# Routed-row layout with one weight per copy, a four-deep metadata ring in the expert loop, and reordered expert matmuls with finer waits

A Trainium2 kernel in raw Bass, reviewed for correctness before it was run.

## The reference

~~~python
import numpy as np
import jax
import jax.numpy as jnp
def _softmax(x, axis=-1):
    return jax.nn.softmax(x, axis=axis)
def _gelu(x):
    return jax.nn.gelu(x, approximate=True)
def _silu(x):
    return jax.nn.silu(x)
def _sigmoid(x):
    return jax.nn.sigmoid(x)
def _layernorm(x, axis=-1, eps=1e-05):
    m = jnp.mean(x, axis=axis, keepdims=True)
    v = jnp.var(x, axis=axis, keepdims=True)
    return (x - m) / jnp.sqrt(v + eps)
def _scatter_add(tgt, idx, src, axis=0):
    return tgt.at[idx].add(src)
def _segment_sum(src, seg, n):
    return jax.ops.segment_sum(src, seg, n)
kernel_name = 'mk_adj_ffn_d1_adj_r2_10da6a'
def setup_inputs(seed: int=0):
    np.random.seed(seed)
    _w = jnp.asarray
    def _rec_inputs():
        import jax
        import jax.numpy as jnp
        _gk = jax.random.key(seed)
        x = -0.0002928 + 1 * jax.random.normal(jax.random.fold_in(_gk, 1), (128, 64, 128), jnp.float32)
        _a = jax.random.bernoulli(jax.random.fold_in(_gk, 2), 0.125, (64, 64))
        _a = jnp.logical_or(_a, jnp.swapaxes(_a, -1, -2))
        _a = jnp.logical_or(_a, jnp.eye(64, dtype=bool))
        adj = _a.astype(jnp.int32)
        return (x, adj)
    x, adj = _rec_inputs()
    def _L0_gnn_setup():
        import jax, jax.numpy as jnp
        import numpy as np
        ALPHA = 0.2
        key = jax.random.key(seed)
        k1, k2, k3, k4 = jax.random.split(key, 4)
        B, N, Din, Dout = (8, 1024, 128, 128)
        h = jax.random.normal(k1, (B, N, Din), dtype=jnp.float32)
        adj = jax.random.randint(k2, (N, N), 0, 2, dtype=jnp.int32)
        w_bound = float(np.sqrt(6.0 / (Din + Dout)))
        a_bound = float(np.sqrt(6.0 / (2 * Dout + 1)))
        W = jax.random.uniform(k3, (Din, Dout), dtype=jnp.float32, minval=-w_bound, maxval=w_bound)
        a = jax.random.uniform(k4, (2 * Dout, 1), dtype=jnp.float32, minval=-a_bound, maxval=a_bound)
        return {'h': h, 'adj': adj, 'W': W, 'a': a}
    _L0_gnn_all = _L0_gnn_setup()
    _L0_gnn_in = {k: v for k, v in _L0_gnn_all.items() if k in ('W', 'a')}
    del _L0_gnn_all
    def _L0_ffn_setup():
        import jax, jax.numpy as jnp
        import numpy as np
        B, S, D, H, E, K = (8, 4096, 128, 512, 8, 2)
        key = jax.random.key(seed)
        ks = jax.random.split(key, 7)
        s_in = 1.0 / np.sqrt(D)
        s_hid = 1.0 / np.sqrt(H)
        return {'x': jax.random.normal(ks[0], (B, S, D), dtype=jnp.float32), 'Wg': jax.random.uniform(ks[1], (E, D), jnp.float32, -s_in, s_in), 'bg': jax.random.uniform(ks[2], (E,), jnp.float32, -s_in, s_in), 'W1': jax.random.uniform(ks[3], (E, H, D), jnp.float32, -s_in, s_in), 'b1': jax.random.uniform(ks[4], (E, H), jnp.float32, -s_in, s_in), 'W2': jax.random.uniform(ks[5], (E, D, H), jnp.float32, -s_hid, s_hid), 'b2': jax.random.uniform(ks[6], (E, D), jnp.float32, -s_hid, s_hid)}
    _L0_ffn_all = _L0_ffn_setup()
    _L0_ffn_in = {k: v for k, v in _L0_ffn_all.items() if k in ('Wg', 'bg', 'W1', 'b1', 'W2', 'b2')}
    del _L0_ffn_all
    return {'x': x, 'adj': adj, 'L0_gnn_W': _L0_gnn_in['W'], 'L0_gnn_a': _L0_gnn_in['a'], 'L0_ffn_Wg': _L0_ffn_in['Wg'], 'L0_ffn_bg': _L0_ffn_in['bg'], 'L0_ffn_W1': _L0_ffn_in['W1'], 'L0_ffn_b1': _L0_ffn_in['b1'], 'L0_ffn_W2': _L0_ffn_in['W2'], 'L0_ffn_b2': _L0_ffn_in['b2']}
def reference(x, adj, L0_gnn_W, L0_gnn_a, L0_ffn_Wg, L0_ffn_bg, L0_ffn_W1, L0_ffn_b1, L0_ffn_W2, L0_ffn_b2):
    import jax
    import jax.numpy as jnp
    def _L0_gnn_ref(h, adj, W, a):
        import jax, jax.numpy as jnp
        import numpy as np
        ALPHA = 0.2
        Wh = jnp.matmul(h, W)
        D = W.shape[1]
        e_src = jnp.matmul(Wh, a[:D])
        e_dst = jnp.matmul(Wh, a[D:])
        e = e_src + jnp.swapaxes(e_dst, 1, 2)
        e = jnp.where(e > 0, e, ALPHA * e)
        mask = (adj > 0)[None, :, :]
        e = jnp.where(mask, e, -jnp.inf)
        alpha_w = jax.nn.softmax(e, axis=-1)
        h_prime = jnp.matmul(alpha_w, Wh)
        return jax.nn.elu(h_prime)
    def _L0_ffn_ref(x, Wg, bg, W1, b1, W2, b2):
        import jax, jax.numpy as jnp
        import numpy as np
        B, S, D, H, E, K = (8, 4096, 128, 512, 8, 2)
        gate_scores = jnp.einsum('bsd,ed->bse', x, Wg) + bg
        topk_scores, topk_idx = jax.lax.top_k(gate_scores, K)
        topk_probs = jax.nn.softmax(topk_scores, axis=-1)
        combine = jnp.sum(topk_probs[..., None] * jax.nn.one_hot(topk_idx, E, dtype=x.dtype), axis=-2)
        out = jnp.zeros_like(x)
        for e in range(E):
            h = jax.nn.relu(jnp.einsum('bsd,hd->bsh', x, W1[e]) + b1[e])
            y = jnp.einsum('bsh,dh->bsd', h, W2[e]) + b2[e]
            out = out + combine[..., e:e + 1] * y
        return out
    x = x + _L0_gnn_ref(_layernorm(x, axis=-1), adj, L0_gnn_W, L0_gnn_a)
    x = x + _L0_ffn_ref(_layernorm(x, axis=-1), L0_ffn_Wg, L0_ffn_bg, L0_ffn_W1, L0_ffn_b1, L0_ffn_W2, L0_ffn_b2)
    return x
_drawn_inputs = setup_inputs
def setup_inputs(seed=0):
    import zlib
    import numpy as np
    out = dict(_drawn_inputs(seed))
    spreads = {}
    factors = {'L0_ffn_b1': 4.006, 'L0_ffn_b2': 3.186}
    for name, (base, spread) in spreads.items():
        noise = np.random.default_rng([zlib.crc32(name.encode()), seed]).standard_normal(out[name].shape)
        drawn = base * np.exp(spread * noise) if base else spread * noise
        out[name] = jnp.asarray(drawn.astype(out[name].dtype))
    for name, factor in factors.items():
        out[name] = (out[name] * factor).astype(out[name].dtype)
    return out
~~~

## The kernel before

This version passed the check below.

Parts that the change does not touch are left out, as marked.

~~~python
import concourse.bass as bass
from concourse import mybir
from contextlib import ExitStack
F32 = mybir.dt.float32
F32R = mybir.dt.float32r
BF16 = mybir.dt.bfloat16
I32 = mybir.dt.int32
U32 = mybir.dt.uint32
ALU = mybir.AluOpType
ACT = mybir.ActivationFunctionType
AX = mybir.AxisListType.X
P = 128
NODES = 64
TOKENS = 128 * NODES
D = 128
H = 512
E = 8
SUB = 4
GROUP = SUB * P
GROUPS = TOKENS // GROUP
HC = H // P
ROW = D + E + 1
ID = D + E
CAP = TOKENS + GROUP
EPS = 1e-5
SLOPE = 0.2
STAGES = 5
MASKED = -1e30
FIRST = 1
C_IDENT = 0
C_BEFORE = C_IDENT + P
C_EXPERT = C_BEFORE + P
C_BASE = C_EXPERT + 2 * SUB * E
C_TOKEN = C_BASE + SUB * E
C_PAD = C_TOKEN + SUB
C_END = C_PAD + SUB
def shape_constants(np):
    c = np.zeros((P, C_END), np.float32)
    c[:, C_IDENT:C_IDENT + P] = np.eye(P)
    c[:, C_BEFORE:C_BEFORE + P] = np.triu(np.ones((P, P)), 1)
    c[:, C_EXPERT:C_BASE] = np.tile(np.arange(E), 2 * SUB)
    c[:, C_BASE:C_TOKEN] = np.tile(np.arange(E) * CAP, SUB)
    c[:, C_TOKEN:C_PAD] = np.arange(SUB)[None, :] * P + np.arange(P)[:, None] - GROUP
    c[:, C_PAD:C_END] = TOKENS + np.arange(P)[:, None] * SUB + np.arange(SUB)[None, :]
    return c
def gnn_moe_kernel(nc, x, adj, w, wt, a, wg_t, bg, w1_t, b1_t, w2_t, b2_t, consts, out):
    ctx = ExitStack()
    with ctx:
        def sb(name, shape, dt=F32):
            return ctx.enter_context(nc.sbuf_tensor(name, shape, dt))
        def sem(name):
            return ctx.enter_context(nc.semaphore(name))
        slots = nc.dram_tensor("expert_slots", [E * CAP, ROW], F32, kind="Internal").ap()
# ... lines 54 to 96 left out
        psum_row = sb("psum_row", [P, SUB])
        prob_t = sb("prob_t", [P, SUB, P])
        inv_sum = sb("inv_sum", [P, SUB])
        hrelu = sb("hrelu", [P, SUB, D])
        hexp = sb("hexp", [P, SUB, D])
        u = sb("u", [P, SUB, D])
        xr = sb("xr", [P, SUB, D])
        x2 = [sb(f"x2_{q}", [P, SUB, D]) for q in range(2)]
        xn2 = [sb(f"xn2_{q}", [P, SUB, D]) for q in range(2)]
        rows = [sb(f"rows{q}", [P, SUB, ROW]) for q in range(2)]
        xn2_t = sb("xn2_t", [P, GROUP])
        logit = sb("logit", [P, SUB, E])
        top = sb("top", [P, SUB, 8])
        top_i = sb("top_i", [P, SUB, 8], U32)
        gap = sb("gap", [P, SUB])
        gap_e = sb("gap_e", [P, SUB])
        gap_1 = sb("gap_1", [P, SUB])
        top_f = sb("top_f", [P, 2, SUB])
        gate_p = sb("gate_p", [P, 2, SUB])
        chosen = sb("chosen", [P, 2, SUB, E])
        weighed = sb("weighed", [P, 2, SUB, E])
        chosen_b = sb("chosen_b", [P, SUB, E], BF16)
        seen_b = sb("seen_b", [P, SUB + 1, E], BF16)
        rank = sb("rank", [P, SUB, E])
        slot_p = sb("slot_p", [P, 2, SUB, E])
        slot_i = [sb(f"slot_i{q}", [P, 2 * SUB], I32) for q in range(2)]
        token_f = sb("token_f", [P, SUB])
        count_f = sb("count_f", [P, E])
        count_i = sb("count_i", [P, E], I32)
        blocks_f = sb("blocks_f", [P, E])
        blocks_i = sb("blocks_i", [P, E], I32)
        blocks_r = sb("blocks_r", [P, E])
        blocks_m = sb("blocks_m", [P, E])
        ones8 = sb("ones8", [P, E])
        until_f = sb("until_f", [P, E])
        until_i = sb("until_i", [P, E], I32)
        xs = sb("xs", [P, SUB, ROW])
        xh = sb("xh", [P, GROUP], F32R)
        xl = sb("xl", [P, GROUP], F32R)
        meta = sb("meta", [P, SUB, E + 1])
        wgt = sb("wgt", [P, 2, SUB])
        tid = sb("tid", [P, 2, SUB], I32)
        hr = x_all[:, 0:HC, :, :].rearrange("p c s d -> p c (s d)")
        hh = sb("hh", [P, HC, GROUP], F32R)
        hl = sb("hl", [P, HC, GROUP], F32R)
        yb = sb("yb", [P, GROUP])
        ys = [sb(f"ys{s}", [P, D]) for s in range(SUB)]
        ysi = [sb(f"ysi{s}", [P, 1], I32) for s in range(SUB)]
        bank = [ctx.enter_context(nc.psum_tensor(f"bank{n}", [P, 512], F32)) for n in range(8)]
        ps_t1, ps_z, ps_wh, ps_tp, ps_av, ps_t3, ps_route, ps_setup = bank
        ps_gate, ps_rank, ps_count = ps_route[:, 0:SUB * E], ps_setup[:, 0:SUB * E], ps_setup[:, 64:64 + E]
        ps_h = bank[0:4]
        ps_x, ps_y, ps_yt = bank[4:7]
        c_w = sem("c_w")
        c_wt = sem("c_wt")
# ... lines 152 to 203 left out
        top_ok = sem("top_ok")
        topi_ok = sem("topi_ok")
        gap_ok = sem("gap_ok")
        gape_ok = sem("gape_ok")
        gap1_ok = sem("gap1_ok")
        topf_ok = sem("topf_ok")
        p1_ok = sem("p1_ok")
        p2_ok = sem("p2_ok")
        chosen_ok = sem("chosen_ok")
        weighed_ok = sem("weighed_ok")
        chosenb_ok = sem("chosenb_ok")
        rowid_ok = sem("rowid_ok")
        rowx_ok = sem("rowx_ok")
        rowp_ok = sem("rowp_ok")
        seen_ok = sem("seen_ok")
        rank_ps = sem("rank_ps")
        rank_ok = sem("rank_ok")
        slotp_ok = sem("slotp_ok")
        token_ok = sem("token_ok")
        slot_ok = sem("slot_ok")
        count_ps = sem("count_ps")
        count_ok = sem("count_ok")
        blocks_ok = sem("blocks_ok")
        table_ok = sem("table_ok")
        pads_out = sem("pads_out")
        xs_in = sem("xs_in")
        xs_ps = sem("xs_ps")
        xh_ok = sem("xh_ok")
        xl_ok = sem("xl_ok")
        meta_ok = sem("meta_ok")
        own_ok = sem("own_ok")
        h_ps = sem("h_ps")
        r_ok = sem("r_ok")
        hh_even_ok = sem("hh_even_ok")
        hh_odd_ok = sem("hh_odd_ok")
        hl_ok = sem("hl_ok")
        y_ps = sem("y_ps")
        yb_ok = sem("yb_ok")
        yt_ps = sem("yt_ps")
        ys_ok = sem("ys_ok")
        dump_ok = sem("dump_ok")
        stood = sem("stood")
        x_in, rows_out, stored = ([sem(f"{n}{q}") for q in range(2)] for n in ("x_in", "rows_out", "stored"))
        added = [sem(f"added{t}") for t in range(SUB)]
        def tiles(ap):
            return ap[:, :].rearrange("p (t j) -> p t j", t=SUB)
        def later(n):
            return not isinstance(n, int) or n > 0
        def by_steps(eng, step):
            def at(t):
                step(t, [t - n if 0 <= t - n < GROUPS else None for n in range(STAGES)], t % 2, t // 2)
            for t in range(6):
                at(t)
# ... lines 257 to 267 left out
        def _(sp):
            sp.dma_start(a_sb[:, :], a).then_inc(c_a, 16)
            sp.dma_start(cst[:, :], consts).then_inc(c_cst, 16)
            sp.dma_start(x_all[:, 0, :, :], x_groups[0]).then_inc(x_in[0], 16)
            sp.dma_start(wt_sb[:, :], wt).then_inc(c_wt, 16)
# ... lines 273 to 279 left out
            with sp.Fori(1, GROUPS // 2) as m:
                for q in range(2):
                    sp.wait_ge(x_in[q], 16 * m)
                    sp.dma_start(x_all[:, bass.ds(2 * m + q, 1), :, :],
                                 x_groups[bass.ds(2 * m + q, 1)].rearrange("g p s d -> p g s d")).then_inc(x_in[q], 16)
            sp.dma_start(w1_raw[:, :, :], w1_t).then_inc(c_w1, 16)
            sp.dma_start(w2_raw[:, :, :, :], w2_t).then_inc(c_w2, 16)
# ... lines 287 to 303 left out
            for q in range(2):
                sp.wait_ge(rows_out[q], 16 * 2 * SUB * (GROUPS // 2))
            def load_block(first_row, i):
                sp.wait_ge(xs_ps, i + FIRST)
                sp.wait_ge(meta_ok, i + FIRST)
                sp.dma_start(xs[:, :, :], slots[bass.ds(first_row, GROUP), :].rearrange("(p s) r -> p s r", s=SUB)
                             ).then_inc(xs_in, 16)
# ... lines 311 to 318 left out
        def stand(pool, before):
            pool.wait_ge(stood, before + FIRST)
            nc.gpsimd.tensor_tensor(pool_scratch[:, :], minus_half[:, 0:1], minus_half[:, 0:1], ALU.add
                                    ).then_inc(stood, 1)
        @block.gpsimd
        def _(pool):
            nc.gpsimd.memset(adj_i[:, :], 0).then_inc(int_zeros, 1)
            nc.gpsimd.memset(minus_half[:, :], -0.5).then_inc(stood, FIRST)
            nc.gpsimd.memset(pad_rows[:, :, :], 0.0).then_inc(row_zeros, 1)
            pool.wait_ge(c_cst, 16)
            pool.wait_ge(row_zeros, 1)
            nc.gpsimd.tensor_copy(pad_rows[:, :, ID].bitcast(I32), cst[:, C_PAD:C_END]).then_inc(pads_ok, 1)
            def step(t, groups, q, m):
                g0, _, gx, _, gr = groups
                if g0 is not None or gx is not None:
                    pool.wait_ge(var_ok, t + 1)
                    if later(t - 2):
                        pool.wait_ge(xn2_ok, SUB * (t - 2))
                    nc.gpsimd.tensor_tensor(rstd[:, :], var_eps[:, :], minus_half[:, :], ALU.pow).then_inc(rstd_ok, 1)
                if gr is not None:
                    pool.wait_ge(slot_ok, gr + 1)
                    pool.wait_ge(rowx_ok, gr + 1)
                    stand(pool, gr)
                    for k in range(2):
                        for j in range(SUB):
                            nc.gpsimd.indirect_dma_start(
                                out=slots, out_offset=bass.IndirectOffsetOnAxis(
                                    ap=slot_i[q][:, k * SUB + j:k * SUB + j + 1], axis=0),
                                in_=rows[q][:, j, :], in_offset=None).then_inc(rows_out[q], 16)
            by_steps(pool, step)
            bounds = block_bounds(pool)
            for q in range(2):
                pool.wait_ge(stored[q], 16 * (GROUPS // 2))
            pool.wait_ge(dump_ok, 16)
            def add_rows(i, experts):
                for t in range(SUB):
                    if t % 2 == 0:
                        pool.wait_ge(ys_ok, 2 * (i + 1) + (FIRST + 1 + t // 2))
                        stand(pool, GROUPS + experts + 2 * (i + 1) + t // 2)
                    nc.gpsimd.indirect_dma_start(
                        out=out, out_offset=bass.IndirectOffsetOnAxis(ap=ysi[t][:, :], axis=0),
                        in_=ys[t][:, :], in_offset=None, compute_op=ALU.add).then_inc(added[t], 16)
            add_rows(-1, 0)
            for e in range(E):
                for t in range(SUB):
                    pool.wait_ge(added[t], bounds[e] * 16 + 16)
                stand(pool, GROUPS + e + 2 * (bounds[e] + 1))
                with pool.Fori(bounds[e], bounds[e + 1]) as i:
                    add_rows(i, e + 1)
            for t in range(SUB):
                pool.wait_ge(added[t], bounds[E] * 16 + 16)
        @block.scalar
        def _(act):
            act.wait_ge(c_cst, 16)
            nc.scalar.copy(act_scratch[:, :], cst[:, 0:1]).then_inc(yb_ok, FIRST)
            act.wait_ge(wa_ps, 1)
            nc.scalar.copy(w_a[:, :, :], ps_setup[:, 0:2 * P].rearrange("p (k j) -> p k j", k=2)).then_inc(wa_ok, 1)
            def step(t, groups, q, m):
                g0, g1, gx, gl, _ = groups
# ... lines 378 to 384 left out
                if gl is not None:
                    act.wait_ge(gap_ok, gl + 1)
                    nc.scalar.activation(gap_e[:, :], gap[:, :], ACT.Exp).then_inc(gape_ok, 1)
                if g1 is not None:
                    act.wait_ge(prob_ps, g1 + 1)
                    if later(g1):
                        act.wait_ge(av_ps, g1)
                    nc.scalar.copy(prob_t[:, :, :], tiles(ps_tp)).then_inc(prob_t_ok, 1)
                if g0 is not None:
                    act.wait_ge(xn1_ps, g0 + 1)
                    if later(g0):
                        act.wait_ge(wh_ps, g0)
                    nc.scalar.copy(xn1_t[:, :], ps_t1[:, :]).then_inc(xn1_t_ok, 1)
                if g1 is not None:
                    act.wait_ge(av_ps, g1 + 1)
# ... lines 400 to 409 left out
                if gx is not None:
                    act.wait_ge(shift_ok, gx + 1)
                    if later(gx - 1):
                        act.wait_ge(rowx_ok, gx - 1)
                    for j in range(SUB):
                        nc.scalar.activation(xn2[q][:, j, :], x2[q][:, j, :], ACT.Identity, bias=shift[:, j:j + 1],
                                             scale=rstd[:, SUB + j:SUB + j + 1]).then_inc(xn2_ok, 1)
                if g0 is not None:
                    act.wait_ge(z_ps, g0 + 1)
                    if later(g0):
                        act.wait_ge(score_ok, g0)
                    nc.scalar.copy(z[:, :, :], tiles(ps_z)).then_inc(z_ok, 1)
                if gx is not None:
                    act.wait_ge(xn2_ps, gx + 1)
                    if later(gx):
                        act.wait_ge(gate_ps, gx)
                    nc.scalar.copy(xn2_t[:, :], ps_t3[:, :]).then_inc(xn2_t_ok, 1)
                if g0 is not None:
                    act.wait_ge(wh_ps, g0 + 1)
                    nc.scalar.copy(wh[:, :, :], tiles(ps_wh)).then_inc(wh_ok, 1)
                if gl is not None:
                    if later(m + (q - 2)):
                        act.wait_ge(rows_out[1 - q], 16 * 2 * SUB * (m + (q - 2)))
                    nc.scalar.copy(rows[1 - q][:, :, 0:D], xn2[1 - q][:, :, :]).then_inc(rowx_ok, 1)
            by_steps(act, step)
            act.wait_ge(c_w1, 16)
            act.wait_ge(c_w2, 16)
            for e in range(E):
                nc.scalar.copy(w1_hi[:, e, :], w1_raw[:, e, :])
                nc.scalar.copy(w2_hi[:, e, :, :], w2_raw[:, e, :, :]).then_inc(hi_ok, 1)
            bounds = block_bounds(act)
            act.wait_ge(c_b1, 16)
            act.wait_ge(c_b2, 16)
            def round_x(i):
                act.wait_ge(xs_ps, i + FIRST + 1)
                nc.scalar.copy(xh[:, :], ps_x[:, :]).then_inc(xh_ok, 1)
            round_x(0)
            for e in range(E):
                with act.Fori(bounds[e], bounds[e + 1]) as i:
                    for c in range(HC):
                        act.wait_ge(h_ps, HC * i + (c + 1))
                        nc.scalar.activation(hr[:, c, :], ps_h[c][:, :], ACT.Relu, bias=b1_sb[:, e, c:c + 1]
                                             ).then_inc(r_ok, 1)
                        if c % 2:
                            nc.scalar.activation(hh[:, c, :], ps_h[c][:, :], ACT.Relu, bias=b1_sb[:, e, c:c + 1]
                                                 ).then_inc(hh_odd_ok, 1)
                    round_x(i + 1)
                    act.wait_ge(y_ps, i + 1)
                    nc.scalar.activation(yb[:, :], ps_y[:, :], ACT.Identity, bias=b2_sb[:, e:e + 1]
                                         ).then_inc(yb_ok, 1)
        @block.vector
        def _(dve):
            nc.vector.memset(ones_b[:, :], 1.0)
            nc.vector.memset(ones8[:, :], 1.0).then_inc(meta_ok, FIRST)
            nc.vector.memset(yb[:, :], 0.0).then_inc(ys_ok, FIRST)
            nc.vector.memset(wgt[:, :, :], 0.0).then_inc(own_ok, FIRST)
            nc.vector.memset(mv[:, :, :, :], 1.0)
            nc.vector.memset(seen_b[:, :, :], 0.0).then_inc(start_ok, 1)
            dve.wait_ge(c_cst, 16)
            nc.vector.tensor_copy(ident_b[:, :], ident)
            nc.vector.tensor_copy(before_b[:, :], cst[:, C_BEFORE:C_BEFORE + P])
            nc.vector.tensor_copy(token_f[:, :], cst[:, C_TOKEN:C_PAD])
            for k in range(2):
                nc.vector.tensor_copy(tid[:, k, :], cst[:, C_PAD:C_END])
            dve.wait_ge(start_ok, 1)
            dve.wait_ge(c_a, 16)
            for k in range(2):
                last = nc.vector.tensor_scalar(a_rep[:, k, :], ones_b[:, :], a_sb[:, k:k + 1], None, ALU.mult)
            last.then_inc(a_rep_ok, 1)
            dve.wait_ge(c_adj0, 16)
            dve.wait_ge(c_adj1, 16)
            for t in range(SUB):
                last = nc.vector.tensor_scalar(mask_b[:, t, :], adj_i[:, :], 0, MASKED, ALU.is_le, ALU.mult)
            last.then_inc(mask_ok, 1)
            def step(t, groups, q, m):
# ... lines 485 to 488 left out
                if gr is not None:
                    dve.wait_ge(rank_ps, gr + 1)
                    nc.vector.tensor_tensor(rank[:, :, :], ps_rank.rearrange("p (t e) -> p t e", t=SUB),
                                            cst[:, C_BASE:C_TOKEN].rearrange("p (t e) -> p t e", t=SUB), ALU.add
                                            ).then_inc(rank_ok, 1)
                if g0 is not None:
                    for j in range(SUB):
                        last = nc.vector.bn_stats(bn[:, 0, j, :], x_all[:, bass.ds(g0, 1), j, :].rearrange("p g d -> p (g d)"))
                    last.then_inc(stats1_ok, 1)
                if gx is not None:
# ... lines 499 to 509 left out
                if gx is not None:
                    dve.wait_ge(hexp_ok, gx + 1)
                    nc.vector.tensor_scalar(u[:, :, :], hexp[:, :, :], 1.0, -1.0, ALU.min, ALU.add).then_inc(u_ok, 1)
                if g0 is not None:
                    for j in range(SUB):
                        last = nc.vector.bn_aggr(mv[:, 0, j, :], bn[:, 0, j, :])
                    last.then_inc(aggr1_ok, 1)
                if gx is not None:
                    dve.wait_ge(u_ok, gx + 1)
                    if later(m - 1):
                        dve.wait_ge(stored[q], 16 * (m - 1))
                    nc.vector.tensor_tensor(x2[q][:, :, :], xr[:, :, :], u[:, :, :], ALU.add).then_inc(x2_ok, 1)
                if gr is not None:
                    dve.wait_ge(slotp_ok, gr + 1)
                    if later(m - 2):
                        dve.wait_ge(rows_out[q], 16 * 2 * SUB * (m - 2))
                    with nc.allow_low_precision(reason="one term of a sum is a slot's number, the others are zero"):
                        nc.vector.tensor_reduce(slot_i[q][:, :], slot_p[:, :, :, :].rearrange("p k t e -> p (k t) e"),
                                                AX, ALU.add).then_inc(slot_ok, 1)
                if gx is not None:
                    dve.wait_ge(x2_ok, gx + 1)
# ... lines 531 to 543 left out
                if gl is not None:
                    if later(gl):
                        dve.wait_ge(rowid_ok, gl)
                        dve.wait_ge(token_ok, gl)
                    nc.vector.tensor_scalar(token_f[:, :], token_f[:, :], float(GROUP), None, ALU.add).then_inc(token_ok, 1)
                if gx is not None:
                    for j in range(SUB):
                        last = nc.vector.bn_aggr(mv[:, 1, j, :], bn[:, 1, j, :])
                    last.then_inc(aggr2_ok, 1)
                if g1 is not None:
                    dve.wait_ge(max_ok, g1 + 1)
                    nc.vector.tensor_scalar(neg_max[:, :], smax[:, :], -1.0, None, ALU.mult).then_inc(neg_ok, 1)
                if normed:
                    if g0 is not None:
# ... lines 558 to 562 left out
                if gl is not None:
# ... lines 564 to 566 left out
                    nc.vector.tensor_tensor(logit[:, :, :], ps_gate.rearrange("p (t e) -> p t e", t=SUB),
                                            bg_sb[:, None, :].to_broadcast([P, SUB, E]), ALU.add).then_inc(logit_ok, 1)
                    dve.wait_ge(logit_ok, gl + 1)
                    if later(gl):
# ... lines 571 to 587 left out
                if g0 is not None:
# ... lines 589 to 591 left out
                    for j in range(SUB):
                        nc.vector.tensor_scalar(xn1[:, j, :], x_all[:, bass.ds(g0, 1), j, :].rearrange("p g d -> p (g d)"),
                                                mv[:, 0, j, 0:1], rstd[:, j:j + 1], ALU.subtract, ALU.mult
                                                ).then_inc(xn1_ok, 1)
                if gl is not None:
                    dve.wait_ge(chosen_ok, gl + 1)
                    nc.vector.tensor_tensor(chosen_b[:, :, :], chosen[:, 0, :, :], chosen[:, 1, :, :], ALU.add
                                            ).then_inc(chosenb_ok, 1)
                if gx is not None:
                    dve.wait_ge(rstd_ok, t + 1)
                    if later(gx):
                        dve.wait_ge(xn2_ok, SUB * gx)
                    nc.vector.scalar_tensor_tensor(shift[:, :], mv[:, 1, :, 0], -1.0, rstd[:, SUB:2 * SUB], ALU.mult, ALU.mult
                                                   ).then_inc(shift_ok, 1)
                if gl is not None:
                    dve.wait_ge(gape_ok, gl + 1)
                    nc.vector.tensor_scalar(gap_1[:, :], gap_e[:, :], 1.0, None, ALU.add).then_inc(gap1_ok, 1)
                    for j in range(SUB):
                        if j == 0:
                            dve.wait_ge(chosenb_ok, gl + 1)
                        dve.wait_ge(seen_ok, 5 * gl + (1 + j))
                        nc.vector.tensor_tensor(seen_b[:, j + 1, :], seen_b[:, j, :], chosen_b[:, j, :], ALU.add
                                                ).then_inc(seen_ok, 1)
                if gl is not None:
                    dve.wait_ge(gap1_ok, gl + 1)
                    nc.vector.reciprocal(gate_p[:, 0, :], gap_1[:, :]).then_inc(p1_ok, 1)
                if g1 is not None:
                    dve.wait_ge(exp_ok, SUB * g1 + SUB)
                    if later(g1):
                        dve.wait_ge(hexp_ok, g1)
                    nc.vector.reciprocal(inv_sum[:, :], psum_row[:, :]).then_inc(inv_ok, 1)
                if gl is not None:
                    dve.wait_ge(p1_ok, gl + 1)
                    nc.vector.tensor_tensor(gate_p[:, 1, :], gap_e[:, :], gate_p[:, 0, :], ALU.mult).then_inc(p2_ok, 1)
                    if later(m + (q - 2)):
                        dve.wait_ge(rows_out[1 - q], 16 * 2 * SUB * (m + (q - 2)))
                    dve.wait_ge(token_ok, gl + 1)
                    nc.vector.tensor_copy(rows[1 - q][:, :, ID].bitcast(I32), token_f[:, :]).then_inc(rowid_ok, 1)
                    dve.wait_ge(p2_ok, gl + 1)
                    nc.vector.tensor_tensor(weighed[:, :, :, :], chosen[:, :, :, :],
                                            gate_p[:, :, :, None].to_broadcast([P, 2, SUB, E]), ALU.mult
                                            ).then_inc(weighed_ok, 1)
                    dve.wait_ge(weighed_ok, gl + 1)
                    nc.vector.tensor_tensor(rows[1 - q][:, :, D:ID], weighed[:, 0, :, :], weighed[:, 1, :, :], ALU.add
                                            ).then_inc(rowp_ok, 1)
            by_steps(dve, step)
            dve.wait_ge(count_ps, 1)
            nc.vector.tensor_copy(count_f[:, :], ps_count).then_inc(count_ok, 1)
            dve.wait_ge(count_ok, 1)
            nc.vector.tensor_copy(count_i[:, :], count_f[:, :])
            nc.vector.tensor_scalar(blocks_f[:, :], count_f[:, :], float(GROUP - 1), 1.0 / GROUP, ALU.add, ALU.mult
                                    ).then_inc(blocks_ok, 1)
            dve.wait_ge(blocks_ok, 1)
            nc.vector.tensor_scalar(blocks_i[:, :], blocks_f[:, :], 0.5 - 0.5 / GROUP, None, ALU.subtract).then_inc(blocks_ok, 1)
# ... lines 646 to 649 left out
            dve.wait_ge(blocks_ok, 4)
            nc.vector.tensor_tensor_scan(until_f[:, :], ones8[:, :], blocks_m[:, :], 0.0, ALU.mult, ALU.add).then_inc(blocks_ok, 1)
            dve.wait_ge(blocks_ok, 5)
            nc.vector.tensor_copy(until_i[:, :], until_f[:, :]).then_inc(table_ok, 1)
            for e in range(E):
                dve.wait_ge(hi_ok, e + 1)
                nc.vector.tensor_tensor(w1_lo[:, e, :], w1_raw[:, e, :], w1_hi[:, e, :].bitcast(F32), ALU.subtract)
                nc.vector.tensor_tensor(w2_lo[:, e, :, :], w2_raw[:, e, :, :], w2_hi[:, e, :, :].bitcast(F32), ALU.subtract
                                        ).then_inc(lo_ok, 1)
            bounds = block_bounds(dve)
            def low_x(i):
                dve.wait_ge(xh_ok, i + 1)
                nc.vector.tensor_tensor(xl[:, :], ps_x[:, :], xh[:, :].bitcast(F32), ALU.subtract).then_inc(xl_ok, 1)
            def keep_meta(i):
                dve.wait_ge(xs_in, 16 * (i + 1))
                dve.wait_ge(own_ok, i + FIRST)
                nc.vector.tensor_copy(meta[:, :, :], xs[:, :, D:ROW]).then_inc(meta_ok, 1)
            def weigh(i):
                parity = (i + 2) & 1
                dve.wait_ge(yt_ps, i + 2)
                for pair in range(2):
                    for t in (2 * pair, 2 * pair + 1):
                        dve.wait_ge(added[t], 16 * (i + 1))
                        nc.vector.tensor_scalar(ys[t][:, :], ps_yt[:, t * D:(t + 1) * D],
                                                wgt[:, bass.ds(parity, 1), t], None, ALU.mult)
                        last = nc.vector.tensor_copy(ysi[t][:, :], tid[:, bass.ds(parity, 1), t])
                    last.then_inc(ys_ok, 1)
            keep_meta(0)
            low_x(0)
            for e in range(E):
                with dve.Fori(bounds[e], bounds[e + 1]) as i:
                    dve.wait_ge(meta_ok, i + FIRST + 1)
                    dve.wait_ge(ys_ok, 2 * i + FIRST)
                    nc.vector.tensor_copy(wgt[:, bass.ds(i & 1, 1), :], meta[:, :, e:e + 1].rearrange("p t k -> p k t"))
                    nc.vector.tensor_copy(tid[:, bass.ds(i & 1, 1), :],
                                          meta[:, :, E:E + 1].rearrange("p t k -> p k t").bitcast(I32)).then_inc(own_ok, 1)
                    for c in range(HC):
                        if c % 2 == 0:
                            dve.wait_ge(r_ok, HC * i + (c + 1))
                            nc.vector.tensor_copy(hh[:, c, :], hr[:, c, :]).then_inc(hh_even_ok, 1)
                        if c == 0:
                            keep_meta(i + 1)
                        if c % 2 == 0:
                            dve.wait_ge(hh_even_ok, HC // 2 * i + (c // 2 + 1))
                        else:
                            dve.wait_ge(hh_odd_ok, HC // 2 * i + (c // 2 + 1))
                        nc.vector.tensor_tensor(hl[:, c, :], hr[:, c, :], hh[:, c, :].bitcast(F32), ALU.subtract
                                                ).then_inc(hl_ok, 1)
                    low_x(i + 1)
                    weigh(i - 1)
            dve.wait_ge(own_ok, bounds[E] + FIRST)
            weigh(bounds[E] - 1)
        @block.tensor
        def _(pe):
            pe.wait_ge(c_cst, 16)
            pe.wait_ge(c_wt, 16)
            pe.wait_ge(a_rep_ok, 1)
            nc.tensor.matmul(ps_setup[:, 0:P], wt_sb[:, :], a_rep[:, 0, :], start=True, stop=True).then_inc(xs_ps, FIRST)
            nc.tensor.matmul(ps_setup[:, P:2 * P], wt_sb[:, :], a_rep[:, 1, :], start=True, stop=True).then_inc(wa_ps, 1)
            def step(t, groups, q, m):
                g0, g1, gx, gl, _ = groups
                if g1 is not None:
                    if later(g1):
                        pe.wait_ge(prob_t_ok, g1)
                    for j in range(SUB):
                        pe.wait_ge(exp_ok, SUB * g1 + (j + 1))
                        last = nc.tensor.transpose(tiles(ps_tp)[:, j, :], prob[:, j, :], ident)
                    last.then_inc(prob_ps, 1)
                if g0 is not None:
                    if later(g0):
                        pe.wait_ge(xn1_t_ok, g0)
                    for j in range(SUB):
# ... lines 722 to 732 left out
                if gl is not None:
# ... lines 734 to 736 left out
                    nc.tensor.matmul(ps_rank, before_b[:, :], chosen_b[:, :, :], start=True, stop=False)
                    nc.tensor.matmul(ps_rank, ones_b[:, :], seen_b[:, 0:SUB, :], start=False, stop=True).then_inc(rank_ps, 1)
                if g0 is not None:
                    pe.wait_ge(xn1_t_ok, g0 + 1)
# ... lines 741 to 767 left out
                if gx is not None:
# ... lines 769 to 773 left out
                    for j in range(SUB):
                        last = nc.tensor.matmul(ps_gate[:, j * E:(j + 1) * E], xn2_t[:, j * P:(j + 1) * P], wg_sb[:, :],
                                                start=True, stop=True)
                    last.then_inc(gate_ps, 1)
            by_steps(pe, step)
            pe.wait_ge(rank_ok, GROUPS)
            nc.tensor.matmul(ps_count, ones_b[:, :], seen_b[:, SUB, :], start=True, stop=True).then_inc(count_ps, 1)
            bounds = block_bounds(pe)
            def transpose_x(i):
                pe.wait_ge(xs_in, 16 * (i + 1))
                for t in range(SUB):
                    last = nc.tensor.transpose(ps_x[:, t * P:(t + 1) * P], xs[:, t, 0:D], ident)
                last.then_inc(xs_ps, 1)
            def transpose_y(i):
                pe.wait_ge(yb_ok, i + (FIRST + 1))
                pe.wait_ge(ys_ok, 2 * i + (2 + FIRST))
                for t in range(SUB):
                    last = nc.tensor.transpose(ps_yt[:, t * D:(t + 1) * D], yb[:, t * P:(t + 1) * P], ident)
                last.then_inc(yt_ps, 1)
            transpose_x(0)
            for e in range(E):
                pe.wait_ge(lo_ok, e + 1)
                with pe.Fori(bounds[e], bounds[e + 1]) as i:
                    pe.wait_ge(xl_ok, i + 1)
                    for c in range(HC):
                        chunk = slice(c * P, (c + 1) * P)
                        nc.tensor.matmul(ps_h[c][:, :], w1_hi[:, e, chunk], xh[:, :], start=True, stop=False)
                        nc.tensor.matmul(ps_h[c][:, :], w1_hi[:, e, chunk], xl[:, :], start=False, stop=False)
                        nc.tensor.matmul(ps_h[c][:, :], w1_lo[:, e, chunk], xh[:, :], start=False, stop=True
                                         ).then_inc(h_ps, 1)
                    transpose_x(i + 1)
                    transpose_y(i - 1)
                    for c in range(HC):
                        pe.wait_ge(hl_ok, HC * i + (c + 1))
                        nc.tensor.matmul(ps_y[:, :], w2_hi[:, e, c, :], hh[:, c, :], start=c == 0, stop=False)
                        nc.tensor.matmul(ps_y[:, :], w2_hi[:, e, c, :], hl[:, c, :], start=False, stop=False)
                        last = nc.tensor.matmul(ps_y[:, :], w2_lo[:, e, c, :], hh[:, c, :], start=False, stop=c == HC - 1)
                    last.then_inc(y_ps, 1)
            transpose_y(bounds[E] - 1)
def kernel(x, adj, L0_gnn_W, L0_gnn_a, L0_ffn_Wg, L0_ffn_bg, L0_ffn_W1, L0_ffn_b1, L0_ffn_W2, L0_ffn_b2):
    import numpy as np
    import concourse.bacc as bacc
    from concourse.bass_utils import run_bass_kernel_spmd
    def laid(v):
        return np.ascontiguousarray(v)
    w1, w2 = np.asarray(L0_ffn_W1), np.asarray(L0_ffn_W2)
    arrays = {
# ... lines 821 to 827 left out
        "w1_t": laid(w1.transpose(2, 0, 1)),
        "b1_t": laid(np.asarray(L0_ffn_b1).reshape(E, HC, P).transpose(2, 0, 1)),
        "w2_t": laid(w2.reshape(E, D, HC, P).transpose(3, 0, 2, 1)),
        "b2_t": laid(np.asarray(L0_ffn_b2).T),
        "consts": shape_constants(np),
    }
    nc = bacc.Bacc("TRN2", target_bir_lowering=False, num_devices=1)
    aps = {n: nc.dram_tensor(n, v.shape, mybir.dt.from_np(v.dtype), kind="ExternalInput").ap() for n, v in arrays.items()}
    out = nc.dram_tensor("out", (TOKENS + GROUP, D), F32, kind="ExternalOutput").ap()
# ... lines 837 to 840 left out
~~~

## The change

Each token's two scattered copies now carry their own gate weight and token id (`ROW = D + 2`). The eight-wide weight vector and the per-expert column pick in the expert loop go away. Weights and ids of loaded blocks are kept in a four-slot ring `meta`, which replaces `meta`, `wgt`, `tid` and the `own_ok` handshake. The tensor engine starts each block's matmuls as soon as the rounded high parts `xh` and `hh` exist, and takes the low-part products last.

~~~diff
--- before.py
+++ after.py
@@ -18,15 +18,16 @@
 SUB = 4
 GROUP = SUB * P
 GROUPS = TOKENS // GROUP
 HC = H // P
-ROW = D + E + 1
-ID = D + E
+WEIGHT, ID = D, D + 1
+ROW = D + 2
 CAP = TOKENS + GROUP
 EPS = 1e-5
 SLOPE = 0.2
 STAGES = 5
 MASKED = -1e30
+META = 4
 FIRST = 1
 C_IDENT = 0
 C_BEFORE = C_IDENT + P
 C_EXPERT = C_BEFORE + P
@@ -102,20 +103,18 @@
         u = sb("u", [P, SUB, D])
         xr = sb("xr", [P, SUB, D])
         x2 = [sb(f"x2_{q}", [P, SUB, D]) for q in range(2)]
         xn2 = [sb(f"xn2_{q}", [P, SUB, D]) for q in range(2)]
-        rows = [sb(f"rows{q}", [P, SUB, ROW]) for q in range(2)]
+        rows = [sb(f"rows{q}", [P, 2, SUB, ROW]) for q in range(2)]
         xn2_t = sb("xn2_t", [P, GROUP])
         logit = sb("logit", [P, SUB, E])
         top = sb("top", [P, SUB, 8])
         top_i = sb("top_i", [P, SUB, 8], U32)
         gap = sb("gap", [P, SUB])
         gap_e = sb("gap_e", [P, SUB])
         gap_1 = sb("gap_1", [P, SUB])
         top_f = sb("top_f", [P, 2, SUB])
-        gate_p = sb("gate_p", [P, 2, SUB])
         chosen = sb("chosen", [P, 2, SUB, E])
-        weighed = sb("weighed", [P, 2, SUB, E])
         chosen_b = sb("chosen_b", [P, SUB, E], BF16)
         seen_b = sb("seen_b", [P, SUB + 1, E], BF16)
         rank = sb("rank", [P, SUB, E])
         slot_p = sb("slot_p", [P, 2, SUB, E])
@@ -132,11 +131,9 @@
         until_i = sb("until_i", [P, E], I32)
         xs = sb("xs", [P, SUB, ROW])
         xh = sb("xh", [P, GROUP], F32R)
         xl = sb("xl", [P, GROUP], F32R)
-        meta = sb("meta", [P, SUB, E + 1])
-        wgt = sb("wgt", [P, 2, SUB])
-        tid = sb("tid", [P, 2, SUB], I32)
+        meta = sb("meta", [P, META, SUB, 2])
         hr = x_all[:, 0:HC, :, :].rearrange("p c s d -> p c (s d)")
         hh = sb("hh", [P, HC, GROUP], F32R)
         hl = sb("hl", [P, HC, GROUP], F32R)
         yb = sb("yb", [P, GROUP])
@@ -209,9 +206,8 @@
         topf_ok = sem("topf_ok")
         p1_ok = sem("p1_ok")
         p2_ok = sem("p2_ok")
         chosen_ok = sem("chosen_ok")
-        weighed_ok = sem("weighed_ok")
         chosenb_ok = sem("chosenb_ok")
         rowid_ok = sem("rowid_ok")
         rowx_ok = sem("rowx_ok")
         rowp_ok = sem("rowp_ok")
@@ -230,9 +226,8 @@
         xs_ps = sem("xs_ps")
         xh_ok = sem("xh_ok")
         xl_ok = sem("xl_ok")
         meta_ok = sem("meta_ok")
-        own_ok = sem("own_ok")
         h_ps = sem("h_ps")
         r_ok = sem("r_ok")
         hh_even_ok = sem("hh_even_ok")
         hh_odd_ok = sem("hh_odd_ok")
@@ -343,9 +338,9 @@
                         for j in range(SUB):
                             nc.gpsimd.indirect_dma_start(
                                 out=slots, out_offset=bass.IndirectOffsetOnAxis(
                                     ap=slot_i[q][:, k * SUB + j:k * SUB + j + 1], axis=0),
-                                in_=rows[q][:, j, :], in_offset=None).then_inc(rows_out[q], 16)
+                                in_=rows[q][:, k, j, :], in_offset=None).then_inc(rows_out[q], 16)
             by_steps(pool, step)
             bounds = block_bounds(pool)
             for q in range(2):
                 pool.wait_ge(stored[q], 16 * (GROUPS // 2))
@@ -429,9 +424,9 @@
                     nc.scalar.copy(wh[:, :, :], tiles(ps_wh)).then_inc(wh_ok, 1)
                 if gl is not None:
                     if later(m + (q - 2)):
                         act.wait_ge(rows_out[1 - q], 16 * 2 * SUB * (m + (q - 2)))
-                    nc.scalar.copy(rows[1 - q][:, :, 0:D], xn2[1 - q][:, :, :]).then_inc(rowx_ok, 1)
+                    nc.scalar.copy(rows[1 - q][:, :, :, 0:D], xn2[1 - q][:, None, :, :].to_broadcast([P, 2, SUB, D])).then_inc(rowx_ok, 1)
             by_steps(act, step)
             act.wait_ge(c_w1, 16)
             act.wait_ge(c_w2, 16)
             for e in range(E):
@@ -461,18 +456,17 @@
         def _(dve):
             nc.vector.memset(ones_b[:, :], 1.0)
             nc.vector.memset(ones8[:, :], 1.0).then_inc(meta_ok, FIRST)
             nc.vector.memset(yb[:, :], 0.0).then_inc(ys_ok, FIRST)
-            nc.vector.memset(wgt[:, :, :], 0.0).then_inc(own_ok, FIRST)
+            nc.vector.memset(meta[:, :, :, :], 0.0)
             nc.vector.memset(mv[:, :, :, :], 1.0)
             nc.vector.memset(seen_b[:, :, :], 0.0).then_inc(start_ok, 1)
             dve.wait_ge(c_cst, 16)
             nc.vector.tensor_copy(ident_b[:, :], ident)
             nc.vector.tensor_copy(before_b[:, :], cst[:, C_BEFORE:C_BEFORE + P])
             nc.vector.tensor_copy(token_f[:, :], cst[:, C_TOKEN:C_PAD])
-            for k in range(2):
-                nc.vector.tensor_copy(tid[:, k, :], cst[:, C_PAD:C_END])
             dve.wait_ge(start_ok, 1)
+            nc.vector.tensor_copy(meta[:, META - 1, :, 1].bitcast(I32), cst[:, C_PAD:C_END])
             dve.wait_ge(c_a, 16)
             for k in range(2):
                 last = nc.vector.tensor_scalar(a_rep[:, k, :], ones_b[:, :], a_sb[:, k:k + 1], None, ALU.mult)
             last.then_inc(a_rep_ok, 1)
@@ -612,29 +606,24 @@
                         dve.wait_ge(seen_ok, 5 * gl + (1 + j))
                         nc.vector.tensor_tensor(seen_b[:, j + 1, :], seen_b[:, j, :], chosen_b[:, j, :], ALU.add
                                                 ).then_inc(seen_ok, 1)
                 if gl is not None:
+                    if later(m + (q - 2)):
+                        dve.wait_ge(rows_out[1 - q], 16 * 2 * SUB * (m + (q - 2)))
                     dve.wait_ge(gap1_ok, gl + 1)
-                    nc.vector.reciprocal(gate_p[:, 0, :], gap_1[:, :]).then_inc(p1_ok, 1)
+                    nc.vector.reciprocal(rows[1 - q][:, 0, :, WEIGHT], gap_1[:, :]).then_inc(p1_ok, 1)
                 if g1 is not None:
                     dve.wait_ge(exp_ok, SUB * g1 + SUB)
                     if later(g1):
                         dve.wait_ge(hexp_ok, g1)
                     nc.vector.reciprocal(inv_sum[:, :], psum_row[:, :]).then_inc(inv_ok, 1)
                 if gl is not None:
                     dve.wait_ge(p1_ok, gl + 1)
-                    nc.vector.tensor_tensor(gate_p[:, 1, :], gap_e[:, :], gate_p[:, 0, :], ALU.mult).then_inc(p2_ok, 1)
-                    if later(m + (q - 2)):
-                        dve.wait_ge(rows_out[1 - q], 16 * 2 * SUB * (m + (q - 2)))
+                    nc.vector.tensor_tensor(rows[1 - q][:, 1, :, WEIGHT], gap_e[:, :], rows[1 - q][:, 0, :, WEIGHT], ALU.mult
+                                            ).then_inc(p2_ok, 1)
                     dve.wait_ge(token_ok, gl + 1)
-                    nc.vector.tensor_copy(rows[1 - q][:, :, ID].bitcast(I32), token_f[:, :]).then_inc(rowid_ok, 1)
-                    dve.wait_ge(p2_ok, gl + 1)
-                    nc.vector.tensor_tensor(weighed[:, :, :, :], chosen[:, :, :, :],
-                                            gate_p[:, :, :, None].to_broadcast([P, 2, SUB, E]), ALU.mult
-                                            ).then_inc(weighed_ok, 1)
-                    dve.wait_ge(weighed_ok, gl + 1)
-                    nc.vector.tensor_tensor(rows[1 - q][:, :, D:ID], weighed[:, 0, :, :], weighed[:, 1, :, :], ALU.add
-                                            ).then_inc(rowp_ok, 1)
+                    nc.vector.tensor_copy(rows[1 - q][:, :, :, ID].bitcast(I32), token_f[:, None, :].to_broadcast([P, 2, SUB])
+                                          ).then_inc(rowid_ok, 1)
             by_steps(dve, step)
             dve.wait_ge(count_ps, 1)
             nc.vector.tensor_copy(count_f[:, :], ps_count).then_inc(count_ok, 1)
             dve.wait_ge(count_ok, 1)
@@ -661,29 +650,26 @@
                 dve.wait_ge(xh_ok, i + 1)
                 nc.vector.tensor_tensor(xl[:, :], ps_x[:, :], xh[:, :].bitcast(F32), ALU.subtract).then_inc(xl_ok, 1)
             def keep_meta(i):
                 dve.wait_ge(xs_in, 16 * (i + 1))
-                dve.wait_ge(own_ok, i + FIRST)
-                nc.vector.tensor_copy(meta[:, :, :], xs[:, :, D:ROW]).then_inc(meta_ok, 1)
+                nc.vector.tensor_copy(meta[:, bass.ds(i & (META - 1), 1), :, :].rearrange("p n t k -> p (n t) k"),
+                                      xs[:, :, WEIGHT:ROW]).then_inc(meta_ok, 1)
             def weigh(i):
-                parity = (i + 2) & 1
+                kept = (i + META) & (META - 1)
+                dve.wait_ge(meta_ok, i + FIRST + 1)
                 dve.wait_ge(yt_ps, i + 2)
-                for pair in range(2):
-                    for t in (2 * pair, 2 * pair + 1):
-                        dve.wait_ge(added[t], 16 * (i + 1))
-                        nc.vector.tensor_scalar(ys[t][:, :], ps_yt[:, t * D:(t + 1) * D],
-                                                wgt[:, bass.ds(parity, 1), t], None, ALU.mult)
-                        last = nc.vector.tensor_copy(ysi[t][:, :], tid[:, bass.ds(parity, 1), t])
-                    last.then_inc(ys_ok, 1)
+                for t in range(SUB):
+                    dve.wait_ge(added[t], 16 * (i + 1))
+                    nc.vector.tensor_scalar(ys[t][:, :], ps_yt[:, t * D:(t + 1) * D],
+                                            meta[:, bass.ds(kept, 1), t, 0], None, ALU.mult)
+                    last = nc.vector.tensor_copy(ysi[t][:, :], meta[:, bass.ds(kept, 1), t, 1].bitcast(I32))
+                    if t % 2:
+                        last.then_inc(ys_ok, 1)
             keep_meta(0)
             low_x(0)
             for e in range(E):
                 with dve.Fori(bounds[e], bounds[e + 1]) as i:
-                    dve.wait_ge(meta_ok, i + FIRST + 1)
                     dve.wait_ge(ys_ok, 2 * i + FIRST)
-                    nc.vector.tensor_copy(wgt[:, bass.ds(i & 1, 1), :], meta[:, :, e:e + 1].rearrange("p t k -> p k t"))
-                    nc.vector.tensor_copy(tid[:, bass.ds(i & 1, 1), :],
-                                          meta[:, :, E:E + 1].rearrange("p t k -> p k t").bitcast(I32)).then_inc(own_ok, 1)
                     for c in range(HC):
                         if c % 2 == 0:
                             dve.wait_ge(r_ok, HC * i + (c + 1))
                             nc.vector.tensor_copy(hh[:, c, :], hr[:, c, :]).then_inc(hh_even_ok, 1)
@@ -696,9 +682,8 @@
                         nc.vector.tensor_tensor(hl[:, c, :], hr[:, c, :], hh[:, c, :].bitcast(F32), ALU.subtract
                                                 ).then_inc(hl_ok, 1)
                     low_x(i + 1)
                     weigh(i - 1)
-            dve.wait_ge(own_ok, bounds[E] + FIRST)
             weigh(bounds[E] - 1)
         @block.tensor
         def _(pe):
             pe.wait_ge(c_cst, 16)
@@ -793,22 +778,28 @@
             transpose_x(0)
             for e in range(E):
                 pe.wait_ge(lo_ok, e + 1)
                 with pe.Fori(bounds[e], bounds[e + 1]) as i:
-                    pe.wait_ge(xl_ok, i + 1)
+                    pe.wait_ge(xh_ok, i + 1)
                     for c in range(HC):
                         chunk = slice(c * P, (c + 1) * P)
                         nc.tensor.matmul(ps_h[c][:, :], w1_hi[:, e, chunk], xh[:, :], start=True, stop=False)
-                        nc.tensor.matmul(ps_h[c][:, :], w1_hi[:, e, chunk], xl[:, :], start=False, stop=False)
-                        nc.tensor.matmul(ps_h[c][:, :], w1_lo[:, e, chunk], xh[:, :], start=False, stop=True
+                        nc.tensor.matmul(ps_h[c][:, :], w1_lo[:, e, chunk], xh[:, :], start=False, stop=False)
+                        if c == 0:
+                            pe.wait_ge(xl_ok, i + 1)
+                        nc.tensor.matmul(ps_h[c][:, :], w1_hi[:, e, chunk], xl[:, :], start=False, stop=True
                                          ).then_inc(h_ps, 1)
                     transpose_x(i + 1)
                     transpose_y(i - 1)
                     for c in range(HC):
+                        if c % 2 == 0:
+                            pe.wait_ge(hh_even_ok, HC // 2 * i + (c // 2 + 1))
+                        else:
+                            pe.wait_ge(hh_odd_ok, HC // 2 * i + (c // 2 + 1))
+                        nc.tensor.matmul(ps_y[:, :], w2_hi[:, e, c, :], hh[:, c, :], start=c == 0, stop=False)
+                        nc.tensor.matmul(ps_y[:, :], w2_lo[:, e, c, :], hh[:, c, :], start=False, stop=False)
                         pe.wait_ge(hl_ok, HC * i + (c + 1))
-                        nc.tensor.matmul(ps_y[:, :], w2_hi[:, e, c, :], hh[:, c, :], start=c == 0, stop=False)
-                        nc.tensor.matmul(ps_y[:, :], w2_hi[:, e, c, :], hl[:, c, :], start=False, stop=False)
-                        last = nc.tensor.matmul(ps_y[:, :], w2_lo[:, e, c, :], hh[:, c, :], start=False, stop=c == HC - 1)
+                        last = nc.tensor.matmul(ps_y[:, :], w2_hi[:, e, c, :], hl[:, c, :], start=False, stop=c == HC - 1)
                     last.then_inc(y_ps, 1)
             transpose_y(bounds[E] - 1)
 def kernel(x, adj, L0_gnn_W, L0_gnn_a, L0_ffn_Wg, L0_ffn_bg, L0_ffn_W1, L0_ffn_b1, L0_ffn_W2, L0_ffn_b2):
     import numpy as np
~~~

## The check

The check is the build for the chip, then a run in the instruction-level simulator with its race detector on. The run must end, and the outputs must be finite and agree with the reference within bounds. The ways it can end:

A. it passes
B. a data race: two accesses to the same memory (SBUF, PSUM or DRAM) that nothing orders, a PSUM bank conflict among them
C. a semaphore race: a wait that different increments can meet, or an increment or clear that is not ordered with a wait and can change what the wait sees
D. deadlock or hang: instructions wait on each other for ever, whether the build finds the cycle, the simulator stops, or the run times out
E. NaN or inf turns up in an output or on the way
F. wrong values: finite, but they differ from the reference by more than the check allows
G. a read of memory that was never written or still holds another tile's data, or an access out of bounds
H. the build refuses the kernel: no space, an operand or instruction that the hardware rules do not allow, or a check of the builder such as low-precision accumulation
I. the chip stops the program with an error

## The review, before the run

**`rows`.**
- ACT writes columns 0:D. DVE writes `WEIGHT` and `ID`. Pool's scatter reads all three.
- Pool waits `slot_ok, gr + 1` and `rowx_ok, gr + 1`. The DVE increment of `slot_ok` for a group comes one step after that group's weight and id writes, so in-order DVE covers both.
- Reuse: the `rows_out[1 - q]` wait now precedes the reciprocal, which has become the first DVE write into the buffer. With t = 2m+q and gl = t-3, earlier uses of that parity are m-2 for q=0 and m-1 for q=1, which is `m + (q - 2)`. Each use is 2·SUB DMAs of 16, and the threshold matches.
- The earlier wait cannot close a cycle. The scatter it needs belongs to Pool step t-1, which needs only DVE work of step t-1 and ACT work of step t-2.
- `rows[..][:, 0, :, WEIGHT]` is read after `p1_ok`.
- Copy k goes out with `slot_i[q][:, k * SUB + j]`, so weight k reaches the expert of choice k. This equals the old one-hot sum at that expert's column.
- Pad rows are zeroed, so their weight is 0.

**`meta` ring.**
- In trip i, `keep_meta(i + 1)` writes slot (i+1)&3 and `weigh(i - 1)` reads (i-1)&3. Blocks i-1, i and i+1 are live, three of four slots.
- The overwritten slot held block i-3, read by `weigh(i - 3)` in trip i-2. `dve.wait_ge(ys_ok, 2 * i + FIRST)` at loop entry shows that read finished.
- `weigh(i)` waits `meta_ok >= i + 2`. The count is FIRST plus i+1 after `keep_meta(i)`, so it is exact. For the final call the threshold is B+1, and `keep_meta(0..B)` gives B+2.
- `weigh(-1)` reads slot 3, which holds zero weights and the pad ids copied after `start_ok`.
- `load_block` still uses `meta_ok` as the release of `xs`, with the same count.
- `ys_ok` still rises twice per block, at odd t, so `add_rows` and `transpose_y` keep their thresholds.

**Tensor engine, first half.**
- `xh_ok >= i + 1` comes from `round_x(i)`, which follows every ACT read of `ps_h` in trip i-1. The banks are therefore free.
- DVE does not read `ps_h` in the expert loop. For trip 0, `round_x(0)` follows ACT's graph-phase reads of these banks.
- `xl_ok` is awaited before c=0's last matmul, hence before `transpose_x(i + 1)` overwrites `ps_x`. Both readers of `ps_x` are covered.
- `xh` and `xl` are rewritten only after `xs_ps` from that transpose.

**Tensor engine, second half.**
- `hh_even_ok` and `hh_odd_ok` each rise HC//2 = 2 times per trip, and the waits use 2i + c//2 + 1.
- `hl_ok` is still awaited for every c, which protects `hr`, `hh` and `hl` from the next trip's writers through `h_ps`.
- `ps_y` is free because `transpose_y(i - 1)` waited `yb_ok >= i + FIRST`.
- One `start` and one `stop` per group remain. Only the fp32 summation order changes.

**Semaphores.** No visible wait remains on `weighed_ok`, `own_ok` or `rowp_ok`. `rowp_ok` stays declared without an increment. A wait on it in an omitted line would hang, but Pool's scatter of `rows` goes through `slot_ok` and `rowx_ok`.

**Shapes.**
- The ACT broadcast copy is [P,2,SUB,D] on both sides.
- `(n t)` merges with step 8 = 4·2.
- The weight scalar is [P,1].
- Ids pass as raw bits through fp32 copies, as before.

**Space.** `rows` grows by 3,936 bytes per partition, about 3.3 KB net. The visible tensors plus a guess at the omitted ones come to roughly 207 KB before and 210 KB after, against the about 208 KiB (about 212,800 bytes) the Trainium skill's SBUF page leaves usable. It fits, but not by much.

**Least trust.** The SBUF margin, followed by `.bitcast(I32)` on a slice with a register offset in `weigh`, a form not shown before.

A 80%, B 4%, C 1%, D 3%, E 1%, F 3%, G 1%, H 6%, I 1%

Forecast: A

## The result

The version passed the check.

## Why

The pass shows that the whole version builds, runs to its end without a reported race, and agrees with the reference. The lines below explain why. Each slip is reasoned from the code and was not run.

**The `meta` ring.** In trip i, `keep_meta(i + 1)` fills slot (i+1)&3, which last held block i-3. That block's reader is `weigh(i - 3)`, called in trip i-2. `ys_ok` starts at FIRST and rises by two per `weigh`, the first call being `weigh(-1)` in trip 0. So `dve.wait_ge(ys_ok, 2 * i + FIRST)` at the loop's entry proves every `weigh` up to block i-2 finished. With two slots, `keep_meta(i + 1)` would overwrite the slot that `weigh(i - 1)` reads later in the same trip, giving blocks the wrong weights and token ids.

**The data behind `weigh`.** `keep_meta(n)` brings `meta_ok` to FIRST + n + 1, and `weigh` waits for exactly `i + FIRST + 1`. `weigh(-1)` uses slot 3, made of zero weights and pad ids. The id copy stands after `dve.wait_ge(start_ok, 1)`, so the memset cannot land over it. Placed before that wait, the copy would have had no semaphore ordering it after the memset.

**`rows` in the graph phase.** The reciprocal is now the first DVE write into this buffer, and the wait on `rows_out[1 - q]` moved up in front of it. For t = 2m + q, group t-3 is use number m-2 (q = 0) or m-1 (q = 1) of its parity, counted from zero. This is `m + (q - 2)`, times 2·SUB DMAs of 16. Left at the id copy, the wait would have let the reciprocal write while the earlier scatter was still reading. Pool's wait on `slot_ok` covers the weights and ids, because DVE writes them one step before that increment.

**Weights.** The scatter pairs `slot_i[q][:, k * SUB + j...]` with `rows[q][:, k, j, :]`. A row sent to choice k's expert therefore carries choice k's weight, the same number the old expert column held. Sending the same k to both copies would have given finite but wrong sums.

**The earlier start of the matmuls.** `xh_ok` at i+1 comes from `round_x(i)`, after ACT's reads of `ps_h` in trip i-1, so for i > 0 banks 0 to 3 are free; DVE does not read them, and for trip 0 `round_x(0)` follows ACT's graph-phase reads of these banks. `xl_ok` is waited for at c == 0, ahead of `transpose_x(i + 1)`, which overwrites the `ps_x` that `low_x(i)` reads. Without that wait, `xl` could be read stale and bank 4 could be written under a reader.

**The second product.** `hh_even_ok` and `hh_odd_ok` each rise twice per trip, which matches `HC // 2 * i + (c // 2 + 1)`. `hl_ok` is still waited for at every c. That also protects `hr`, since the next trip's `h_ps` follows it on PE. `start=c == 0` remains on the first matmul issued to `ps_y`, and `stop` moved to the new last one.

**Not settled.** The pass does not give the SBUF margin, only that the kernel was built. It does not show how close the result lies to the bound, nor whether the reordering saves time. Some lines are omitted, so waits there are known only through the pass.

## On a chip

The run was in a simulator, so timing on silicon and the gain from starting matmuls earlier are open. Token ids travel as int32 bits through the fp32 copy in `keep_meta`, where small ids are subnormal patterns; the Trainium skill's page on DVE scalar operands reports raw bits intact for raw-bit mode, and nothing shown settles a plain fp32 copy on the chip. The version before used the same kind of copy in its own `keep_meta`.

## The review in hindsight

The forecast was right. The deciding step was the ring count: "Blocks i-1, i and i+1 are live, three of four slots", followed by naming the wait on `ys_ok` that proves the old reader finished. The second was asking, for each wait that became weaker or moved, which accesses the old wait had covered. That is how `xl_ok` was tied to `transpose_x(i + 1)` and `hl_ok` to `hr`.

The space estimate rested on a guess at omitted tensors. The build accepted the size, but "It fits, but not by much" remains unconfirmed as a margin. The register-offset `.bitcast(I32)` in `weigh`, named as a doubtful form, was accepted by the builder. The review did not name the ids' subnormal patterns; it let the raw-bit copies stand with "as before", which is enough for this check because the earlier version passed it with the same kind of copy.

## What to carry to other kernels

When a ring replaces a handshake, list the blocks live at the moment of each write, find the last reader of the slot being overwritten, and name the wait that proves it finished. When a wait is moved or replaced by an earlier one, write down every buffer the old wait protected and find a remaining wait for each. When a write into a shared buffer moves earlier in the code, check that its reuse wait still stands in front of it.
